# A change to a kernel

A Trainium2 kernel in raw Bass. Each change is traced through the code before it is run; then its result is given, and at the end why.

## The inputs

From the reference program:

~~~python
kernel_name = 'mk_macaron_d2_jaxref_r8_de8af8'
~~~

The reference program's inputs, by name, type and shape:

~~~text
L0_attn_xq: float32 [8, 512, 128]
L0_attn_time_mix_k: float32 [1, 1, 128]
L0_attn_time_mix_v: float32 [1, 1, 128]
L0_attn_time_mix_r: float32 [1, 1, 128]
L0_attn_time_mix_g: float32 [1, 1, 128]
L0_attn_time_decay: float32 [16]
L0_attn_time_faaaa: float32 [16]
L0_attn_W_r: float32 [128, 128]
L0_attn_W_k: float32 [128, 128]
L0_attn_W_v: float32 [128, 128]
L0_attn_W_g: float32 [128, 128]
L0_attn_W_o: float32 [128, 128]
L0_attn_ln_w: float32 [128]
L0_attn_ln_b: float32 [128]
L0_ffn_w_router: float32 [128, 8]
L0_ffn_w_gating: float32 [128, 8]
L0_ffn_w_gate: float32 [8, 128, 512]
L0_ffn_w_up: float32 [8, 128, 512]
L0_ffn_w_down: float32 [8, 512, 128]
L1_attn_w_qkv: float32 [3, 16, 8, 128]
L1_attn_w_o: float32 [128, 128]
L1_ffn_router_w: float32 [8, 128]
L1_ffn_router_b: float32 [8]
L1_ffn_expert_w: float32 [8, 128, 128]
L1_ffn_expert_b: float32 [8, 128]
~~~

## The kernel

This version passes the check below. Parts that the changes do not touch are left out, as marked.

~~~python
from contextlib import ExitStack
import concourse.bass as bass
import numpy as np
from concourse import mybir
F32 = mybir.dt.float32
F16 = mybir.dt.float16
BF16 = mybir.dt.bfloat16
ALU = mybir.AluOpType
ACT = mybir.ActivationFunctionType
AX_X = mybir.AxisListType.X
ds = bass.ds
P = 128
# ... lines 13 to 24 left out
NB, S, C = 8, 512, 128
SUB = S // P
NS = NB * SUB
E, F = 8, 512
# ... lines 29 to 35 left out
CHUNKS = E * FC
AHEAD = 3
HSLOTS = 4
LEAD = 2 * SUB
# ... lines 40 to 57 left out
def build(nc, x, ffn_router, ffn_w, lin, col, bias, con, half, big, out):
    with ExitStack() as ctx:
        def sb(name, cols, dt=F32):
            return ctx.enter_context(nc.sbuf_tensor(name, [P, cols], dt))
        def sem(name):
            return ctx.enter_context(nc.semaphore(name))
# ... lines 64 to 66 left out
        x_tok = sb("x_tok", NS * C)
# ... lines 68 to 161 left out
        e_prob = [carve(SUB) for _ in range(2)]
        e_out = [carve(S, F16) for _ in range(2)]
        e_pick = carve(S)
# ... lines 165 to 205 left out
        def stack_tile(t, odd, g, rows=slice(0, P), a=0, n=S):
# ... lines 207 to 210 left out
        def sub(t, s, n=1):
            return t[:, ds(s * P, n * P)]
# ... lines 213 to 221 left out
        def xseq(t, b, before=0):
# ... lines 223 to 229 left out
        s_x = [sem(n) for n in ("x_loaded_first", "x_loaded_second", "x_loaded_rest")]
        s_fr = sem("ffn_router_loaded")
        s_con1, s_con = sem("first_consts_loaded"), sem("other_consts_loaded")
        s_lin = sem("other_weights_loaded")
        s_wraw = [sem(f"ffn_w_loaded{q}") for q in range(2)]
        s_pool_const = sem("pool_consts_set")
        s_bz = sem("bias_rows_cleared")
        s_frhi, s_frlo, s_whi, s_wlo = sem("router_hi"), sem("router_lo"), sem("ffn_w_hi"), sem("ffn_w_lo")
        s_bn, s_mv, s_var, s_rstd, s_xn, s_xT, s_xhi, s_xlo = [sem(n) for n in (
            "bn_stats_done", "mean_var_done", "var_ready", "rstd_ready", "x_norm_ready", "xT_in_psum",
            "x_hi_ready", "x_lo_ready")]
        s_lg, s_lgs, s_exp, s_cw, s_cwin = [sem(n) for n in (
            "logits_in_psum", "logits_shifted", "logits_exp", "cw_ready", "cw_in_use")]
        s_rstep = sem("routing_step")
        ROUTE_STEPS = 8
        s_g, s_u, s_s, s_h, s_hhi, s_vlo, s_plo, s_hfree = [sem(n) for n in (
            "gate_in_psum", "up_in_psum", "gate_act_ready", "h_ready", "h_hi_ready", "h_lo_ready_by_vector",
            "h_lo_ready_by_pool", "h_slot_free")]
        s_acc = sem("expert_added")
        s_ewhi, s_ewlo, s_bhi, s_blo = [sem(n) for n in ("e_w_hi", "e_w_lo", "bias_hi", "bias_lo")]
        s_elg, s_esh, s_eexp, s_erec, s_eprob, s_enot, s_eoutp, s_eout = [sem(n) for n in (
            "e_logits_in_psum", "e_logits_shifted", "e_exp", "e_sum_inverse", "e_prob_ready", "e_not_chosen",
            "e_not_chosen_transposed", "e_not_chosen_rows")]
        s_erows_in, s_erows = sem("e_rows_loaded"), sem("e_rows_set")
        s_xres = sem("e_xT_residual_in_psum")
# ... lines 255 to 260 stand in the diff
            plan.append(dict(i=i, kind=kind, n0=i * NS, use=seen[kind], next=PHASES[i + 1:i + 2]))
            seen[kind] += 1
        def splits(f, b):
            return f == 0 and isinstance(b, int) and b == 0
        def next_weights(ph, b):
            return bool(ph["next"]) and isinstance(b, int) and b == NB - 2
# ... lines 267 to 278 left out
        def begin(eng, i):
            if i == 0:
                return
            before = plan[i - 1]
            if before["kind"] == "F":
                eng.wait_ge(s_acc, (before["use"] + 1) * NB * E)
            if before["kind"] == "E":
                eng.wait_ge(s_eadd, (before["use"] + 1) * NS + LEAD)
            if before["kind"] == "R":
                eng.wait_ge(s_rout, NB + 1)
            if before["kind"] == "M":
                eng.wait_ge(s_mout, NB)
        s_rset, s_rexp, s_rwhi, s_rwlo = sem("rwkv_setup"), sem("rwkv_exps"), sem("rwkv_w_hi"), sem("rwkv_w_lo")
        s_rp, s_rhi, s_rlo, s_rdec, s_kp, s_khi, s_klo = [sem(n) for n in (
            "r_in_psum", "r_hi_ready", "r_lo_ready", "r_decay_ready", "k_in_psum", "k_hi_ready", "k_lo_ready")]
        s_y8, s_ysq, s_gvarp, s_gvar, s_grstd, s_gp, s_sg, s_gwide, s_grb, s_yn, s_yg, s_yghi, s_yglo, s_rop, s_rout = [
            sem(n) for n in ("gn_centred", "gn_squares", "gn_var_in_psum", "gn_var_ready",
                             "gn_rstd_ready", "g_in_psum", "silu_g_ready", "gn_rstd_repeated", "gn_rstd_in_psum", "gn_normed",
                             "y_gated", "y_hi_ready", "y_lo_ready", "rwkv_out_in_psum", "rwkv_added")]
        s_kv, s_kw, s_vbyh, s_stp, s_stm, s_state, s_av = [sem(n) for n in (
            "kv_in_psum", "k_weighted", "v_by_head", "state_in_psum", "state_masked", "state_ready", "att_used")]
        s_rrest, s_krest = sem("r_rest_in_psum"), sem("k_rest_in_psum")
        s_rstk = [sem(f"r_stack_loaded{g}") for g in range(NG)]
        s_krstk = [sem(f"k_stack_loaded{g}") for g in range(NG)]
        s_rzero, s_vcen = sem("rwkv_zeros_set"), sem("value_weights_centred")
        s_attp, s_attw = sem("att_in_psum"), sem("att_weighted")
        s_mset, s_mwhi, s_mwlo = sem("attention_setup"), sem("attention_w_hi"), sem("attention_w_lo")
        s_mqp, s_mqhi, s_mqlo, s_mkp, s_mkhi, s_mklo, s_mvp, s_mv_in = [sem(n) for n in (
            "mq_in_psum", "mq_hi_ready", "mq_lo_ready", "mk_in_psum", "mk_hi_ready", "mk_lo_ready", "mv_in_psum", "mv_ready")]
        s_yTp, s_yohi, s_yolo, s_mop, s_mout = [sem(n) for n in (
            "my_transposed", "my_hi_ready", "my_lo_ready", "attention_out_in_psum", "attention_added")]
        s_mqst = [sem(f"mq_stack_loaded{g}") for g in range(NG)]
        s_mkst = [sem(f"mk_stack_loaded{g}") for g in range(NG)]
        s_mmax = [sem(f"max_row_loaded{g}") for g in range(NG)]
        s_mTp, s_mTc, s_yraw, s_ytp, s_drec, s_ytok = [
            sem(n) for n in ("max_transposed", "max_copied", "weighted_values_copied", "weighted_values_transposed",
                             "denominator_rec", "attention_normed")]
        s_p1, s_p1used = sem("scores_by_query_in_psum"), sem("scores_by_query_used")
        s_p2, s_p2exp = sem("scores_by_key_in_psum"), sem("probs_ready")
        s_pmask, s_pvq = sem("probs_masked"), sem("probs_used")
        block = ctx.enter_context(nc.Block())
        PIECES = [[(0, 0)], [(1, 0)], [(2, 0), (3, 2 * P)]]
        TILES = [(i, r, pieces) for i, pieces in enumerate(PIECES) for r in range(HG)]
# ... lines 322 to 327 stand in the diff
            return by(parts[g * GC:(g + 1) * GC, :], PARTS)
        SCORED, USED = KT * NG, 2 * SUB
        @block.sync
        def _(sp):
            def load_x(b):
                sp.dma_start(x_tok[:, b * S:(b + 1) * S], x[:, b * S:(b + 1) * S]).then_inc(s_x[min(b, 2)], 16)
            con_first, half_first = CON["head_mean"][0], HALF["ones"][0]
            load_x(0)
            sp.dma_start(con_sb[:, 0:con_first], con[:, 0:con_first]).then_inc(s_con1, 16)
            sp.dma_start(col_sb[:], col).then_inc(s_con1, 16)
            sp.dma_start(fr_raw[:], ffn_router).then_inc(s_fr, 16)
            sp.dma_start(half_sb[:, 0:half_first], half[:, 0:half_first]).then_inc(s_con1, 16)
            for e in range(E):
                if e >= 2:
                    sp.wait_ge(s_wlo, 3 * (e - 1))
                q = e % 2
                sp.dma_start(raw[:, 3 * F * q:3 * F * (q + 1)], ffn_w[e]).then_inc(s_wraw[q], 16)
# ... lines 345 to 349 left out
            sp.dma_start(con_sb[:, con_first:], con[:, con_first:]).then_inc(s_con, 16)
            sp.dma_start(half_sb[:, half_first:], half[:, half_first:HALF_LOADED]).then_inc(s_con, 16)
            sp.dma_start(big_sb[:], big).then_inc(s_con, 16)
            sp.wait_ge(s_wlo, 3 * E)
            sp.dma_start(raw[:, 0:LIN_N], lin).then_inc(s_lin, 16)
            sp.wait_ge(s_bz, 1)
            sp.dma_start(bias_raw[32:33, :], bias[0:1, :]).then_inc(s_lin, 16)
            sp.dma_start(bias_raw[64:65, :], bias[1:2, :]).then_inc(s_lin, 16)
            sp.wait_ge(s_lin, 48)
            def rwkv():
                sp.wait_ge(s_rzero, SUB + 3)
                def load(b, ready, parts, stack, done):
                    sp.wait_ge(ready, b + 1)
                    if b > 1:
                        sp.wait_ge(s_attp, SUB * (b - 1))
                    for g in range(NG):
                        sp.dma_start(stack_tile(stack, b % 2, g), stack_rows(parts, g)).then_inc(done[g], 16)
# ... lines 367 to 375 left out
            sp.dma_start(e_rows[0:E, :], half[0:E, EXPERT_ROWS:HALF_N]).then_inc(s_erows_in, 16)
            def attention():
                sp.wait_ge(s_mset, 2)
                def q_load(b, g):
                    sp.wait_ge(s_mqlo, b + 1)
                    if b > 1:
                        sp.wait_ge(s_p2, SCORED + KT * (NG * (b - 2) + g + 1))
                    sp.dma_start(q_stack[b % 2][g], stack_rows(q_parts, g)).then_inc(s_mqst[g], 16)
                def k_load(b, g):
                    sp.wait_ge(s_mklo, b + 1)
                    if b > 1:
                        sp.wait_ge(s_p2, SCORED + KT * (NG * (b - 2) + g + 1))
                    sp.dma_start(k_stack[b % 2][g], stack_rows(k_parts, g)).then_inc(s_mkst[g], 16)
                def max_rows(u):
                    b, g = u // NG, u % NG
                    sp.wait_ge(s_mTc, u + 1)
                    sp.dma_start(q_stack[b % 2][g][MAX_ROW:P:HR, :], max_row[0:HG * SUB, :]).then_inc(s_mmax[g], 16)
# ... lines 393 to 396 left out
                for b in range(NB):
# ... lines 398 to 408 left out
                    max_rows(u + 2)
                    max_rows(u + 3)
# ... lines 411 to 420 stand in the diff
                pool.wait_ge(s_var, n + SUB)
                pool.tensor_tensor(ln_rstd[:], ln_var[:], neg_half[:, 0:SUB], ALU.pow).then_inc(s_rstd, SUB)
# ... lines 423 to 430 left out
            def ffn(ph, start, rest):
                f, n0 = ph["use"], ph["n0"]
                r0, c0, q0 = f * NB, f * NB * CHUNKS, f * NB * E
                def exps(r, q):
                    pool.wait_ge(s_lgs, r + 1)
                    c = slice(q * 2 * E, (q + 1) * 2 * E)
                    pool.tensor_tensor(lg_exp[:, c], e_const[:], lg_shift[:, c], ALU.pow).then_inc(s_exp, 1)
# ... lines 438 to 451 left out
                def body(b, last):
                    c = c0 + b * CHUNKS
                    for k in range(CHUNKS):
                        if not (last and k + 2 >= CHUNKS):
                            h_low(c + k + 2, (k + 2) % CHUNKS, opens_late(f, b) and k + 2 < CHUNKS)
                        if opens_late(f, b):
                            rwkv(plan[ph["i"] - 1], k)
                        if not f and next_weights(ph, b) and k % 4 == 0 and 0 < k <= 4 * SUB:
                            pool.memset(v_by_head[k // 4 - 1], 0.0).then_inc(s_rzero, 1)
                        if not f and next_weights(ph, b) and k == 20:
                            for t in (r_parts, kr_parts):
                                pool.memset(t[:, (PARTS - 1) * S:PARTS * S], 0.0).then_inc(s_rzero, 1)
# ... lines 464 to 469 stand in the diff
                            clear_bias()
                        if k == 16 and f and next_weights(ph, b):
# ... lines 472 to 479 left out
            def moe(ph):
                n0, use = ph["n0"], ph["use"]
                t0 = use * NS
                def norm(bx):
                    n = n0 + SUB * bx
                    pool.wait_ge(s_rstd, n + SUB)
                    pool.wait_ge(s_xT, n)
                    for q in range(SUB):
                        ins = pool.tensor_scalar(x_norm[:, q * P:(q + 1) * P], sub(x_tok, SUB * (bx % NB) + q), ln_neg[:, q:q + 1],
                                                 ln_rstd[:, q:q + 1], ALU.add, ALU.mult)
                    ins.then_inc(s_xn, SUB)
                def add(b):
                    pool.wait_ge(s_ez, t0 + SUB * (b + 1) + SUB)
                    pool.tensor_tensor(seq(x_tok, b), seq(x_tok, b), e_z[b % 2], ALU.add).then_inc(s_eadd, SUB)
                if use == 0:
                    begin(pool, ph["i"])
                    pool.memset(q_parts[:, 3 * S:4 * S], 0.0).then_inc(s_mset, 1)
                    pool.memset(k_parts[:, 3 * S:4 * S], M_UP).then_inc(s_mset, 1)
                    for v in v_aug:
                        pool.memset(v, 0.0).then_inc(s_mset, 1)
                    pool.wait_ge(s_mset, 4)
# ... lines 501 to 515 stand in the diff
                    n = n0 + SUB * bx
                    pool.wait_ge(s_rstd, n + SUB)
                    pool.wait_ge(s_xT, n)
                    for q in range(SUB):
                        ins = pool.tensor_scalar(x_norm[:, q * P:(q + 1) * P], sub(x_tok, SUB * (bx % NB) + q), ln_neg[:, q:q + 1],
                                                 ln_rstd[:, q:q + 1], ALU.add, ALU.mult)
                    ins.then_inc(s_xn, SUB)
# ... lines 523 to 533 left out
                last = NB + 2 if ph["next"] else NB
# ... lines 535 to 546 left out
            def attention(ph, start, rest):
# ... lines 548 to 584 left out
        def _(act):
# ... lines 586 to 701 left out
            def moe(ph, start, rest):
                n0, use = ph["n0"], ph["use"]
                t0, b0 = use * NS, use * NB
                prep_at = (6, 5)[use]
                def exps(b):
                    act.wait_ge(s_esh, b + 1)
                    act.activation(e_exp, e_shift, ACT.Exp, scale=W_DOWN).then_inc(s_eexp, 1)
                def weights(b, odd):
                    act.wait_ge(s_erec, b + 1)
                    act.activation(e_prob[odd], e_rec, ACT.Copy, scale=0.5 * W_DOWN).then_inc(s_eprob, 1)
                def others(b, odd, at=4):
                    act.wait_ge(s_eoutp, b + 1)
                    if not isinstance(b, int) or b > 1:
                        act.wait_ge(s_ey, SUB * b - SUB)
                    act.activation(e_out[odd][0:E, :], bank(at)[0:E], ACT.Copy, scale=E_OUT).then_inc(s_eout, 1)
                def weigh(t, b, k, odd):
                    act.wait_ge(s_epick, t + 3)
                    act.wait_ge(s_eprob, b + 1)
                    act.wait_ge(s_eadd, SUB * b + SUB)
                    c = slice(k * P, (k + 1) * P)
                    act.activation(e_z[odd][:, c], e_pick[:, c], ACT.Copy, scale=e_prob[odd][:, k:k + 1]).then_inc(s_ez, 1)
                def prep_xlo(b, bx):
                    act.wait_ge(s_xres, b + 1)
                    act.activation(xseq(x_lo, bx), prep_psum(prep_at), ACT.Copy).then_inc(s_xlo, SUB)
# ... lines 726 to 729 left out
                if use and start:
# ... lines 731 to 739 left out
                    if what in range(SUB):
                        weigh(t0 + SUB * b + what, b0 + b, what, b % 2)
                if not rest:
                    return
                if use == 0:
                    begin(act, ph["i"])
                    others(b0, 0)
                def body(b, odd, prep, more):
# ... lines 748 to 755 stand in the diff
                        if k == 3 and more:
# ... lines 757 to 767 stand in the diff
                    body(0, 0, True, True)
                body(1, 1, True, True)
# ... lines 770 to 772 left out
                body(NB - 2, 0, ph["next"], True)
                body(NB - 1, 1, ph["next"], False)
            def rwkv(ph, early=None, late=None):
# ... lines 776 to 778 left out
                def high(b, at, ready, loaded, parts, done):
# ... lines 780 to 876 left out
            def attention(ph, start, rest):
# ... lines 878 to 893 left out
                def exps(u, g, t):
                    i, r, pieces = TILES[t]
                    w = TILE_W[i]
                    act.wait_ge(s_p2, SCORED + KT * u + t + 1)
                    act.wait_ge(s_pvq, SUB * u + pieces[-1][0] + 1)
                    act.activation(probs[g % 2][i][:, r * w:(r + 1) * w], bank(4 + t % 2, 0, w), ACT.Exp, scale=R_SCALE).then_inc(s_p2exp, 1)
# ... lines 900 to 922 left out
                    return
                begin(act, ph["i"])
# ... lines 925 to 938 stand in the diff
                    if before:
                        values(u - 1)
# ... lines 941 to 1001 left out
                    if prep:
                        prep_xT(n0 + SUB * b + LEAD, (b + 2) % NB, 7)
# ... lines 1004 to 1007 left out
                moe(nxt, (0, 0), False)
                moe(nxt, (0, 1), False)
# ... lines 1010 to 1017 stand in the diff
                    ffn(ph, (1, 2) if ph["i"] == 0 else (), True)
                elif ph["kind"] == "M":
                    attention(ph, 0, True)
# ... lines 1021 to 1025 left out
        def _(dve):
            def prep_bn(n, s):
                for q in range(SUB):
                    ins = dve.bn_stats(ln_stat[:, 6 * q:6 * q + 6], sub(x_tok, s + q))
                ins.then_inc(s_bn, SUB)
                dve.wait_ge(s_bn, n + SUB)
            def prep_aggr(n, negate=False):
                for q in range(SUB):
                    ins = dve.bn_aggr(ln_mv[:, 2 * q:2 * q + 2], ln_stat[:, 6 * q:6 * q + 6])
                ins.then_inc(s_mv, SUB)
                dve.wait_ge(s_mv, n + SUB)
                if negate:
                    dve.tensor_scalar(ln_neg[:], ln_mv[:, 0:2 * SUB:2], -1.0, None, ALU.mult)
                dve.tensor_scalar(ln_var[:], ln_mv[:, 1:2 * SUB:2], LN_EPS, None, ALU.add).then_inc(s_var, SUB)
            def prep_norm(n, s, parts=range(SUB)):
                if parts[0] == 0:
                    dve.wait_ge(s_rstd, n + SUB)
                    dve.wait_ge(s_xT, n)
                for q in parts:
                    ins = dve.tensor_scalar(x_norm[:, q * P:(q + 1) * P], sub(x_tok, s + q), ln_mv[:, 2 * q:2 * q + 1],
                                            ln_rstd[:, q:q + 1], ALU.subtract, ALU.mult)
                if parts[-1] == SUB - 1:
                    ins.then_inc(s_xn, SUB)
# ... lines 1049 to 1053 left out
            def ffn(ph, start, rest):
                f, n0 = ph["use"], ph["n0"]
                r0, c0, q0 = f * NB, f * NB * CHUNKS, f * NB * E
# ... lines 1057 to 1069 left out
                def exp_sums(r):
                    ex = lg_exp.rearrange("p (g s e) -> p g s e", g=SUB, s=2)
                    dve.wait_ge(s_exp, SUB * (r + 1))
                    dve.tensor_reduce(sm_sum, by(lg_exp, 2 * SUB), AX_X, ALU.add).then_inc(s_rstep, 1)
                    dve.tensor_tensor(by(cw_num, SUB), ex[:, :, 0], ex[:, :, 1], ALU.mult).then_inc(s_rstep, 1)
                def cw_sums(r):
# ... lines 1076 to 1078 left out
                    dve.tensor_reduce(cw_sum, by(cw_num, SUB), AX_X, ALU.add).then_inc(s_rstep, 1)
                def cw_divisor(r):
                    step(r, 6)
                    dve.tensor_tensor(cw_den, cw_sum, cw_eps, ALU.add).then_inc(s_rstep, 1)
# ... lines 1083 to 1106 left out
                def add_expert(q, e, b):
                    dve.wait_ge(s_hfree, HSLOTS + FC * (q + 1))
                    dve.wait_ge(s_acc, q)
                    for n in range(SUB):
                        x_sub = x_tok[:, ds(b * S + n * P, P)]
                        ins = dve.scalar_tensor_tensor(x_sub, bank(2 + e % 2, n * P, (n + 1) * P), cw[:, n * E + e:n * E + e + 1], x_sub,
                                                       ALU.mult, ALU.add)
                    ins.then_inc(s_acc, 1)
                def rwkv_rates():
# ... lines 1116 to 1119 left out
                    dve.tensor_scalar(mix_scale[:, 4:8], col_("mix"), -W_UP, W_UP, ALU.mult, ALU.add).then_inc(s_rset, 1)
# ... lines 1121 to 1129 left out
                def rwkv_weights(j, k):
                    if k == 0 and j == 0:
# ... lines 1132 to 1134 left out
                        dve.scalar_tensor_tensor(by(values, H), over(g_var[:, 0:H], H, K), -1.0 / K, by(values, H), ALU.mult, ALU.add).then_inc(s_vcen, 1)
# ... lines 1136 to 1208 left out
                def body(b, last):
# ... lines 1210 to 1213 left out
                    nx = n0 + SUB * b + LEAD
                    bx = (b + 2) % NB if static else b + 2
                    for k in range(CHUNKS):
# ... lines 1217 to 1237 left out
                        if prep and k == 6:
                            if static and b >= NB - 2:
                                dve.wait_ge(s_acc, q0 + E * (bx + 1))
                            prep_bn(nx, SUB * bx)
                        if prep and k == 7:
                            prep_aggr(nx)
                        if prep and k in (10, 11):
# ... lines 1245 to 1250 stand in the diff
                        if splits(f, b) and k % FC == 3 and k < FC * (E - 2):
                            split_weight(2 + k // FC, 2)
# ... lines 1253 to 1271 left out
            def moe(ph, start, rest):
                n0, use = ph["n0"], ph["use"]
                t0, b0 = use * NS, use * NB
                def step(b, k):
                    dve.wait_ge(s_estep, b * E_STEPS + k)
                def route(b):
# ... lines 1278 to 1281 left out
                def select(b):
# ... lines 1283 to 1289 left out
                def invert_sum(b):
                    dve.wait_ge(s_eexp, b + 1)
                    dve.tensor_reduce(e_sum, by(e_exp, SUB), AX_X, ALU.add).then_inc(s_estep, 1)
                    step(b, 4)
                    dve.wait_ge(s_eprob, b)
                    dve.reciprocal(e_rec, e_sum).then_inc(s_erec, 1)
                def pick_expert(t, k):
                    dve.wait_ge(s_ey, t + 1)
# ... lines 1298 to 1303 stand in the diff
                if use == 0 and start:
                    route(b0)
                    select(b0)
                    invert_sum(b0)
                if use and start:
                    b, what = start
                    if what == "route":
                        route(b0 + b)
                    if what == "select":
                        select(b0 + b)
                    if what == "invert":
                        invert_sum(b0 + b)
                    if what == "spread":
                        prep_bn(n0 + SUB * b, SUB * b)
                    if what == "statistics":
                        statistics(b)
                    if what in range(SUB):
                        pick_expert(t0 + SUB * b + what, what)
                if not rest:
# ... lines 1323 to 1335 stand in the diff
                            if b + 3 >= NB:
                                dve.wait_ge(s_eadd, t0 + SUB * (b + 4 - NB) + LEAD)
                            if use:
                                dve.wait_ge(s_mout, b + 4)
# ... lines 1340 to 1346 stand in the diff
                        if k == 3 and more:
                            invert_sum(b0 + b + 1)
            def rwkv(ph, early=None, late=None):
# ... lines 1350 to 1361 left out
                def new_state(b, n, at=KV):
# ... lines 1363 to 1370 left out
                    dve.scalar_tensor_tensor(state[n + 1], state[n], w_chunk, st_new, ALU.mult, ALU.add).then_inc(s_state, 1)
                def weigh(u, n):
                    dve.wait_ge(s_attp, u + 1)
                    dve.wait_ge(s_av, u + 3)
                    dve.tensor_tensor(att[n % 2], psum[:, ATT * BANK:(ATT + HG) * BANK], w_intra, ALU.mult).then_inc(s_attw, 1)
                def variance(b):
                    dve.wait_ge(s_gvarp, b + 1)
                    at, a = gn_set(b)[7]
                    dve.tensor_scalar(gn_set(b)[4], bank(at, a, a + SUB * H), GN_EPS, None, ALU.add).then_inc(s_gvar, 1)
# ... lines 1380 to 1385 left out
                def gated(b):
# ... lines 1387 to 1389 left out
                    dve.scalar_tensor_tensor(y_g, y_n, col_("ln_b"), silu_g, ALU.add, ALU.mult).then_inc(s_yg, 1)
                def add(b):
                    dve.wait_ge(s_rop, b + 1)
                    dve.scalar_tensor_tensor(seq(x_tok, b), bank(gn_set(b)[6]), W_DOWN, seq(x_tok, b), ALU.mult, ALU.add).then_inc(s_rout, 1)
# ... lines 1394 to 1466 left out
            def attention(ph, start, rest):
# ... lines 1468 to 1474 left out
                def maxima(u, g, n):
                    if n == 0 and not (isinstance(u, int) and u < 2):
                        dve.wait_ge(s_mTp, u - 1)
                    dve.wait_ge(s_p1, QT * u + n + 1)
# ... lines 1479 to 1497 left out
                def add(b, at=7):
                    dve.wait_ge(s_mop, b + 2)
                    dve.scalar_tensor_tensor(seq(x_tok, b), bank(at), W_DOWN, seq(x_tok, b), ALU.mult, ALU.add).then_inc(s_mout, 1)
                if start:
                    q_low(0, 5)
# ... lines 1503 to 1513 stand in the diff
                    nx, bx = n0 + SUB * b + LEAD, (b + 2) % NB
                    if prep:
                        prep_bn(nx, SUB * bx)
# ... lines 1517 to 1572 left out
                    if prep:
                        prep_low(nx, bx, 7)
                for b in range(NB):
                    body(b)
                moe(nxt, (0, 1), False)
# ... lines 1578 to 1589 stand in the diff
            for ph in plan:
                if ph["kind"] == "F":
                    ffn(ph, (1, 3, 2) if ph["i"] == 0 else (), True)
                elif ph["kind"] == "M":
                    attention(ph, 0, True)
# ... lines 1595 to 1599 left out
        def _(pe):
# ... lines 1601 to 1606 left out
            def keep_warm(n, at):
                for _ in range(4 * n):
                    pe.matmul(bank(at, 0, P), ident16, ident16, start=True, stop=True)
# ... lines 1610 to 1613 left out
            def ffn(ph, start, rest):
                f, n0 = ph["use"], ph["n0"]
                r0, c0, q0 = f * NB, f * NB * CHUNKS, f * NB * E
                def logits(r, b):
# ... lines 1618 to 1676 left out
                def body(b, last):
                    c, q = c0 + b * CHUNKS, q0 + b * E
                    static = isinstance(b, int)
                    for k in range(CHUNKS):
# ... lines 1681 to 1697 left out
                        if k % FC == 0 and not (static and b == 0 and f == 0 and k < 2 * FC):
                            pe.wait_ge(s_acc, q + k // FC - 1)
# ... lines 1700 to 1712 left out
            def moe(ph, start, rest):
                n0, use = ph["n0"], ph["use"]
                t0, b0 = use * NS, use * NB
# ... lines 1716 to 1720 left out
                def logits(b, s, n):
# ... lines 1722 to 1729 left out
                def products(t, s, k, halves=range(2)):
                    pe.wait_ge(s_epick, t + 1)
                    for half_of in halves:
                        a = half_of * BANK
                        three(bank(2 * (k % 2) + half_of), parts(s), ecols(a, a + BANK), True, False)
                def bias_and_others(b, k, odd):
                    if k == 0:
                        pe.wait_ge(s_eout, b + 1)
                    for half_of in range(2):
                        a = half_of * BANK
                        ins = pe.matmul(bank(2 * (k % 2) + half_of), e_out[odd][:, k * P:(k + 1) * P], bias_w[:, a:a + BANK], start=False, stop=True)
                    ins.then_inc(s_ey, 1)
                def others(b, at=4):
                    pe.wait_ge(s_enot, b + 1)
                    pe.wait_ge(s_eout, b)
                    for k in range(SUB):
                        ins = pe.matmul(bank(at, k * P, (k + 1) * P)[0:E], e_not[:, k * E:(k + 1) * E], ident16, start=True, stop=True)
                    ins.then_inc(s_eoutp, 1)
# ... lines 1748 to 1754 left out
                def residual(n, bx):
                    pe.wait_ge(s_xhi, n + SUB)
                    pe.matmul(prep_psum(prep_at), e_minus, xseq(x_hi, bx), start=False, stop=True, skip_group_check=True).then_inc(s_xres, 1)
# ... lines 1758 to 1762 left out
                if use and start:
# ... lines 1764 to 1770 left out
                    if what in range(2 * SUB):
                        k = what // 2
                        if k < 2:
                            pe.wait_ge(s_p1used, QT * UNITS + 1 + k)
                        products(t0 + SUB * b + k, SUB * b + k, k, (what % 2,))
                    if what in ("bias 0", "bias 1", "bias 2", "bias 3"):
                        bias_and_others(b0 + b, int(what[-1]), b % 2)
# ... lines 1778 to 1802 stand in the diff
                        if k == 3 and more:
# ... lines 1804 to 1811 stand in the diff
                with pe.Fori(1, NB // 2 - 1) as pair:
                    for odd in range(2):
                        body(2 * pair + odd, odd, False, True, True)
                body(NB - 2, 0, False, ph["next"], True)
                body(NB - 1, 1, False, ph["next"], False)
            pe.sem_inc(s_hfree, HSLOTS)
            pe.sem_inc(s_epick, 2)
            pe.sem_inc(s_ez, SUB)
            pe.sem_inc(s_eadd, LEAD)
            for s in (s_rout, s_mop):
                pe.sem_inc(s, 1)
            def rwkv(ph, early=None, late=None):
# ... lines 1824 to 2005 left out
                pe.wait_ge(s_xlo, plan[ph["i"] + 1]["n0"] + LEAD)
                ffn(plan[ph["i"] + 1], (2,), False)
                g_proj(NB - 1)
            def attention(ph, start, rest):
# ... lines 2010 to 2023 left out
                def v_proj(b):
                    pe.wait_ge(s_mTc, NG * (b - 1) + 3 if b else 1)
                    for n in range(SUB):
                        ins = three(bank(7, n * P, (n + 1) * P), [xchunk(t, b, n, 0) for t in (x_hi, x_lo)], wv)
                    ins.then_inc(s_mvp, 1)
                def max_rows(b, g):
                    u = NG * b + g
                    if g == 0 and b > 1:
                        pe.wait_ge(s_mout, b - 1)
                    if g == 1 and b == 0:
                        pe.wait_ge(s_mv_in, 1)
                    if g == 1 and b > 0:
                        pe.wait_ge(s_xlo, n0 + SUB * b + LEAD)
                    if g == 2 and b < NB - 1:
                        pe.wait_ge(s_mklo, b + 2)
                    if g == 3 and b < NB - 1:
                        pe.wait_ge(s_mv_in, b + 2)
                    if (g > 1 and b == NB - 1) or (g == 0 and b == 1):
                        pe.wait_ge(s_mTc, u)
                    if g == 3 and b == NB - 1:
                        pe.wait_ge(s_esh, NB + 1)
                    pe.wait_ge(s_p1used, QT * (u + 1) + 2)
                    pe.transpose(bank(7, 0, P)[0:HG * SUB], neg_max[g % 2], ident).then_inc(s_mTp, 1)
                def head(r):
                    return slice(r * HR, (r + 1) * HR)
                def by_key(u, b, g, t, odd):
                    i, r, pieces = TILES[t]
                    if t == 0:
                        pe.wait_ge(s_mmax[g], 16 * (b + 1))
                    pe.wait_ge(s_p2exp, KT * u + t + 1)
                    for j, at in pieces:
                        ins = pe.matmul(bank(4 + t % 2, at, at + S - j * P), k_stack[odd][g][head(r), j * P:(j + 1) * P], q_stack[odd][g][head(r), j * P:S],
                                        start=True, stop=True)
                    ins.then_inc(s_p2, 1)
                def by_query(u, g, n, odd):
                    first, pieces = query_tile(n)
                    if n == 0:
                        pe.wait_ge(s_mqst[g], 16 * (u // NG + 1))
                        pe.wait_ge(s_mkst[g], 16 * (u // NG + 1))
                    pe.wait_ge(s_p1used, QT * u + n + 1)
                    for m, (i, at) in enumerate(pieces):
                        for x in range(2):
                            rows = head(first + x)
                            pe.matmul(bank(2 * (n % 2) + x, at, at + (i + 1) * P), q_stack[odd][g][rows, i * P:(i + 1) * P], k_stack[odd][g][rows, 0:(i + 1) * P],
                                      start=m == 0, stop=False, skip_group_check=True)
                def causal(u, n):
                    for i, at in query_tile(n)[1]:
                        for x in range(2):
                            ins = pe.matmul(bank(2 * (n % 2) + x, at + i * P, at + (i + 1) * P), ident_b, keys_after,
                                            start=False, stop=True, skip_group_check=True)
                    ins.then_inc(s_p1, 1)
# ... lines 2075 to 2108 left out
                if start == 1:
                    for c, n in ((s_p1used, 2), (s_p2exp, 2), (s_p2, SCORED), (s_pvq, USED)):
                        pe.sem_inc(c, n)
# ... lines 2112 to 2119 stand in the diff
                    out_proj(NB - 1, 6)
# ... lines 2121 to 2152 stand in the diff
                    by_key(u, b, 0, 4, odd)
                    if before:
                        weighted_values(u - 1, b - 1, 3, 1 - odd, 3)
                    by_key(u, b, 0, 5, odd)
                    by_query(u + 2, 2, 2, odd)
                    causal(u + 2, 2)
                    by_query(u + 2, 2, 3, odd)
# ... lines 2160 to 2278 left out
                    if more:
                        causal(u + 5, 2)
                        max_rows(b + 1, 0)
                    else:
                        moe(nxt, (0, 1), False)
                        pe.wait_ge(s_mout, NB - 1)
                        moe(nxt, (0, "others"), False)
                    by_key(u + 3, b, 3, 6, odd)
                    if more:
# ... lines 2288 to 2295 stand in the diff
                        by_query(u + 5, 1, 4, 1 - odd)
                    by_key(u + 3, b, 3, 9, odd)
# ... lines 2298 to 2303 stand in the diff
                    if more:
                        by_query(u + 5, 1, 5, 1 - odd)
                    by_key(u + 3, b, 3, 10, odd)
                    by_key(u + 3, b, 3, 11, odd)
                    if more:
                        causal(u + 5, 5)
# ... lines 2310 to 2312 left out
                moe(nxt, (0, "bias 1"), False)
                for j in range(2):
                    weighted_values(UNITS - 1, NB - 1, NG - 1, 1, j)
# ... lines 2316 to 2324 stand in the diff
                transpose_values(UNITS - 1)
                pe.wait_ge(s_p2exp, KT * UNITS + 2)
                moe(nxt, (2, "turn x"), False)
                moe(nxt, (1, "others"), False)
            for ph in plan:
# ... lines 2330 to 2364 left out
    after = np.where(c[None, :] > c[:, None], NEG_BIG, 0.0)
    big = np.concatenate([np.eye(P), after, after.T], axis=1)
    return (np.concatenate([con[n] for n in CON], axis=1), np.concatenate([half[n] for n in HALF], axis=1), big.astype(mybir.dt.np(BF16)))
def lay_out(v):
# ... lines 2369 to 2380 left out
    bias = np.concatenate([v["L1_ffn_expert_b"].reshape(E * C), v["L1_ffn_router_b"]])
    return dict(x=x, ffn_router=np.concatenate([v["L0_ffn_w_router"], v["L0_ffn_w_gating"]], axis=1),
                ffn_w=np.concatenate([v["L0_ffn_w_gate"], v["L0_ffn_w_up"], down], axis=2),
                lin=np.concatenate([lin[n] for n in LIN], axis=1), col=np.concatenate([col[n] for n in COL], axis=1),
                bias=np.stack([bias, bias]), con=con, half=half, big=big)
# ... lines 2386 to 2397 left out
~~~

## The check

Each version is built for the chip and then run in the instruction-level simulator with its race detector on. The run must end, and the outputs must be finite and agree with the reference within bounds. A version can fail by a data race, a semaphore race, a deadlock, NaN or inf, wrong values, a read of memory that it has not written, or a refusal by the build. The simulator fills memory that was never written with NaN and refuses most reads of bytes that still belong to an earlier tile. The race detector takes semaphore waits and drains, with what follows from them, as order. Queue order serves between TensorE's matmuls and transposes, except in the row-tile case below; on another engine it does not order a compute instruction's write after an earlier compute instruction's read, whatever the distance. It also counts as data races, when nothing orders them, two engines on one PSUM bank and 32-partition quadrant, reads included; two matmuls from different row tiles of one tiling mode into one bank and quadrant; and two Pool instructions in which different Q7 cores both read or both write the same 16 partitions, the cores being counted from each operand's start partition. A wait on an engine's compute instruction covers its earlier compute instructions. Most reads of SBUF or PSUM bytes last written under another tensor's name are refused, padding included.

## Change 1, to the kernel above

~~~diff
--- before.py
+++ after.py
@@ -255,6 +255,7 @@
         s_estep = sem("e_routing_step")
         E_STEPS = 4
         s_ey, s_epick, s_ez, s_eadd = [sem(n) for n in ("e_experts_in_psum", "e_expert_picked", "e_weighted", "e_added")]
+        s_elast = sem("last_batch_added")
         s_st = sem("stored")
         plan, seen = [], dict(F=0, E=0, R=0, M=0)
         for i, kind in enumerate(PHASES):
@@ -322,6 +323,7 @@
         KT = len(TILES)
         UNITS = NB * NG
         QT = 6
+        OPENED = 4
         def query_tile(n):
             return (2, 0)[n % 2], ([(3, 0)], [(2, 0), (0, 3 * P)], [(1, 0)])[n // 2]
         def stack_rows(parts, g):
@@ -411,10 +413,13 @@
                     if more:
                         max_rows(u + 4)
             attention()
-            for b in range(NB):
+            for b in range(NB - 1):
                 sp.wait_ge(s_eadd, plan[-1]["use"] * NS + SUB * (b + 1) + LEAD)
                 sp.dma_start(out[:, b * S:(b + 1) * S], x_tok[:, b * S:(b + 1) * S]).then_inc(s_st, 16)
-            sp.wait_ge(s_st, 16 * NB)
+            for s in range(SUB * (NB - 1), NS):
+                sp.wait_ge(s_elast, s - SUB * (NB - 1) + 1)
+                sp.dma_start(out[:, s * P:(s + 1) * P], sub(x_tok, s)).then_inc(s_st, 16)
+            sp.wait_ge(s_st, 16 * (NB - 1 + SUB))
         @block.gpsimd
         def _(pool):
             def prep_rstd(n):
@@ -464,6 +469,8 @@
                             pool.tensor_scalar(minus, ident16, -W_UP, None, ALU.mult).then_inc(s_rzero, 1)
                         if k == 9 and (not isinstance(b, int) or b < NB - 2 or ph["next"]):
                             prep_rstd(n0 + SUB * b + LEAD)
+                        if k == 22 and last and ph["next"] == ("E",):
+                            prep_rstd(n0 + SUB * b + LEAD + SUB)
                         if k in (7, 11, 15, 19) and not last:
                             exps(r0 + b + 1, k // 4 - 1)
                         if k == 24 and splits(f, b):
@@ -501,15 +508,17 @@
                     for v in v_aug:
                         pool.memset(by(v, SUB * H)[:, :, K:2 * K], 1.0).then_inc(s_mset, 1)
                 last = NB + 2 if ph["next"] else NB
-                prep_rstd(n0 + LEAD)
-                norm(2)
+                if use:
+                    prep_rstd(n0 + LEAD)
+                    norm(2)
                 for b in range(NB):
                     if b:
                         add(b - 1)
                     if b + 3 < last:
                         prep_rstd(n0 + SUB * (b + 3))
                         norm(b + 3)
-                add(NB - 1)
+                if use == 0:
+                    add(NB - 1)
             def rwkv(ph, late=None):
                 n0 = ph["n0"]
                 def norm(bx):
@@ -748,8 +757,8 @@
                     bx = (b + 2) % NB if isinstance(b, int) else b + 2
                     for k in range(SUB):
                         if use and isinstance(b, int) and b == 1 and k == 0:
+                            prep_xlo(b0, LEAD // SUB)
                             attention(plan[ph["i"] - 1], 3, False)
-                            prep_xlo(b0, LEAD // SUB)
                             weights(b0 + 1, 1)
                         if k == 2 and prep:
                             prep_xT(n0 + SUB * b + LEAD, bx, prep_at)
@@ -757,11 +766,12 @@
                             others(b0 + b + 1, 1 - odd)
                         if k == 3 and prep:
                             prep_xlo(b0 + b, bx)
-                        weigh(t0 + SUB * b + k, b0 + b, k, odd)
+                        if k == 0 and not more and ph["next"] == ("M",):
+                            attention(plan[ph["i"] + 1], 1, False)
+                        if more or use == 0:
+                            weigh(t0 + SUB * b + k, b0 + b, k, odd)
                         if k == 0 and more:
                             exps(b0 + b + 1)
-                        if k == 1 and not more and ph["next"] == ("M",):
-                            attention(plan[ph["i"] + 1], 1, False)
                     if more:
                         weights(b0 + b + 1, 1 - odd)
                 if use == 0:
@@ -925,14 +935,14 @@
                 nxt = plan[ph["i"] + 1]
                 act.wait_ge(s_mset, 6)
                 max_copy(0, None)
+                for t in range(OPENED):
+                    exps(0, 0, t)
                 v_copy(0, 0)
                 def body(b):
                     odd, u, before, more = b % 2, NG * b, b > 0, b < NB - 1
                     prep = b < NB - 2 or ph["next"]
-                    exps(u, 0, 0)
-                    exps(u, 0, 1)
-                    exps(u, 0, 2)
-                    exps(u, 0, 3)
+                    for t in range(0 if before else OPENED, 4):
+                        exps(u, 0, t)
                     exps(u, 0, 4)
                     max_copy(u + 1, (b, 1))
                     exps(u, 0, 5)
@@ -1010,8 +1020,8 @@
                 values(UNITS - 1)
                 moe(nxt, (0, 2), False)
                 moe(nxt, (1, "exps"), False)
+                moe(nxt, (2, "x high"), False)
                 moe(nxt, (0, 3), False)
-                moe(nxt, (2, "x high"), False)
                 moe(nxt, (1, "others"), False)
             for ph in plan:
                 if ph["kind"] == "F":
@@ -1245,6 +1255,14 @@
                             prep_norm(nx, SUB * bx, range(2 * (k - 10), 2 * (k - 10) + 2))
                         if prep and k == 18:
                             prep_low(nx, bx, 4)
+                        if last and ph["next"] == ("E",):
+                            if k == 20:
+                                dve.wait_ge(s_acc, q0 + E * (LEAD // SUB + 1))
+                                prep_bn(nx + SUB, LEAD)
+                            if k == 21:
+                                prep_aggr(nx + SUB)
+                            if k in (24, 25):
+                                prep_norm(nx + SUB, LEAD, range(2 * (k - 24), 2 * (k - 24) + 2))
                         if splits(f, b) and k % FC == 0 and k < FC * (E - 2):
                             split_weight(2 + k // FC, 0)
                             split_weight(2 + k // FC, 1)
@@ -1298,6 +1316,11 @@
                     dve.wait_ge(s_ez, t + 1)
                     experts = psum[:, 2 * (k % 2) * BANK:2 * (k % 2 + 1) * BANK]
                     dve.tensor_reduce(e_pick[:, k * P:(k + 1) * P], experts.rearrange("p (e c) -> p c e", e=E), AX_X, ALU.max).then_inc(s_epick, 1)
+                def add_picked(b, k):
+                    dve.wait_ge(s_epick, t0 + SUB * b + k + 3)
+                    dve.wait_ge(s_eprob, b0 + b + 1)
+                    x_sub = sub(x_tok, SUB * b + k)
+                    dve.scalar_tensor_tensor(x_sub, e_pick[:, k * P:(k + 1) * P], e_prob[b % 2][:, k:k + 1], x_sub, ALU.mult, ALU.add).then_inc(s_elast, 1)
                 def statistics(bx):
                     dve.wait_ge(s_xn, n0 + SUB * bx)
                     prep_aggr(n0 + SUB * bx, True)
@@ -1323,13 +1346,14 @@
                     return
                 if use == 0:
                     begin(dve, ph["i"])
-                    prep_bn(n0 + LEAD, LEAD)
-                    statistics(2)
                 last = NB + 2 if ph["next"] else NB
                 for b in range(use, NB):
                     more = b < NB - 1
                     for k in range(SUB):
-                        pick_expert(t0 + b * SUB + k, k)
+                        if not (use and b == 1 and k == 0):
+                            pick_expert(t0 + b * SUB + k, k)
+                        if use and not more:
+                            add_picked(b, k)
                         if k == 0 and more:
                             route(b0 + b + 1)
                         if k == 0 and b + 3 < last:
@@ -1340,7 +1364,7 @@
                             prep_bn(n0 + SUB * (b + 3), SUB * ((b + 3) % NB))
                         if k == 1 and more:
                             select(b0 + b + 1)
-                        if k == 1 and not more and ph["next"] == ("M",):
+                        if k == 0 and not more and ph["next"] == ("M",):
                             attention(plan[ph["i"] + 1], 1, False)
                         if k == 2 and b + 3 < last:
                             statistics(b + 3)
@@ -1503,11 +1527,11 @@
                     k_low(0, 4)
                 if not rest:
                     return
-                begin(dve, ph["i"])
                 nxt = plan[ph["i"] + 1]
                 for u in range(2):
                     for n in range(QT):
                         maxima(u, u, n)
+                begin(dve, ph["i"])
                 def body(b):
                     odd, u, before, more = b % 2, NG * b, b > 0, b < NB - 1
                     prep = b < NB - 2 or ph["next"]
@@ -1578,12 +1602,13 @@
                 moe(nxt, (2, "spread"), False)
                 moe(nxt, (2, "statistics"), False)
                 moe(nxt, (0, 2), False)
+                moe(nxt, (1, "route"), False)
+                moe(nxt, (1, "select"), False)
                 moe(nxt, (0, 3), False)
-                moe(nxt, (1, "route"), False)
                 normalise(UNITS - 1, NB - 1, NG - 1, 1)
-                moe(nxt, (1, "select"), False)
                 moe(nxt, (3, "spread"), False)
                 out_low(NB - 1, 6)
+                moe(nxt, (1, 0), False)
                 moe(nxt, (1, "invert"), False)
                 moe(nxt, (3, "statistics"), False)
                 add(NB - 1, 6)
@@ -1778,25 +1803,27 @@
                 if not rest:
                     return
                 if use == 0:
+                    others(b0)
+                    pe.wait_ge(s_acc, 2 * NB * E - 1)
+                    products(t0 + 1, 1, 1, (0,))
+                    bias_and_others(b0, 0, 0)
                     begin(pe, ph["i"])
-                    products(t0 + 1, 1, 1)
-                    others(b0)
-                    for k in range(2):
-                        bias_and_others(b0, k, 0)
+                    products(t0 + 1, 1, 1, (1,))
+                    bias_and_others(b0, 1, 0)
                 def body(b, odd, first, prep, more):
                     nx, sx = n0 + SUB * b + LEAD, SUB * b + LEAD
                     for k in range(SUB):
                         if not (first and k < 2):
                             products(t0 + b * SUB + k, b * SUB + k, k)
                             if use and isinstance(b, int) and b == 1 and k == 0:
+                                residual(n0 + LEAD, LEAD // SUB)
                                 attention(plan[ph["i"] - 1], 3, False)
-                                residual(n0 + LEAD, LEAD // SUB)
                             if use and isinstance(b, int) and b == 1 and k == 1:
                                 attention(plan[ph["i"] - 1], 4, False)
                             bias_and_others(b0 + b, k, odd)
                         if k == (1 if first else 0) and more:
                             logits(b0 + b + 1, sx - SUB, nx)
-                        if k == 1 and not more and ph["next"] == ("M",):
+                        if k == 0 and not more and ph["next"] == ("M",):
                             attention(plan[ph["i"] + 1], 1, False)
                         if k == 2 and prep:
                             turn(nx)
@@ -1804,8 +1831,6 @@
                             others(b0 + b + 1)
                         if k == 3 and prep:
                             residual(nx, (b + 2) % NB if isinstance(b, int) else b + 2)
-                        if k == 3 and not more and ph["next"] == ("M",):
-                            attention(plan[ph["i"] + 1], 2, False)
                 if use == 0:
                     body(0, 0, True, True, True)
                 body(1, 1, False, True, True)
@@ -2112,8 +2137,6 @@
                     pe.wait_ge(s_mwlo, 1)
                     q_proj(0, 5)
                     k_proj(0, 4)
-                if start == 2:
-                    keep_warm(4, 7)
                 if start == 3:
                     transpose_out(NB - 1, 1, 6)
                 if start == 4:
@@ -2121,32 +2144,48 @@
                 if not rest:
                     return
                 nxt = plan[ph["i"] + 1]
-                pe.wait_ge(s_epick, NS + 2)
+                for n in range(2):
+                    pe.wait_ge(s_epick, NS + 1 + n)
+                    by_query(0, 0, n, 0)
+                    causal(0, n)
                 pe.wait_ge(s_xlo, n0 + LEAD)
-                for u in range(2):
-                    for n in range(QT):
-                        by_query(u, u, n, 0)
-                        causal(u, n)
-                        keep_warm(1, 6)
-                        if u == 1 and n == 1:
-                            max_rows(0, 0)
-                        if u == 1 and n == 4:
-                            v_proj(0)
+                for n in range(2, QT):
+                    by_query(0, 0, n, 0)
+                    causal(0, n)
+                    keep_warm(1, 6)
+                by_query(1, 1, 0, 0)
+                causal(1, 0)
+                keep_warm(1, 6)
+                max_rows(0, 0)
+                for n in range(1, 4):
+                    by_query(1, 1, n, 0)
+                    causal(1, n)
+                    keep_warm(1, 6)
+                for t in range(2):
+                    by_key(0, 0, 0, t, 0)
+                by_query(1, 1, 4, 0)
+                causal(1, 4)
+                for t in range(2, OPENED):
+                    by_key(0, 0, 0, t, 0)
+                v_proj(0)
+                by_query(1, 1, 5, 0)
+                causal(1, 5)
                 def body(b):
                     odd, u, before, more = b % 2, NG * b, b > 0, b < NB - 1
                     prep = b < NB - 2 or ph["next"]
                     if before:
                         weighted_values(u - 1, b - 1, 3, 1 - odd, 0)
                     by_query(u + 2, 2, 0, odd)
-                    by_key(u, b, 0, 0, odd)
-                    by_key(u, b, 0, 1, odd)
                     if before:
+                        by_key(u, b, 0, 0, odd)
+                        by_key(u, b, 0, 1, odd)
                         weighted_values(u - 1, b - 1, 3, 1 - odd, 1)
                     causal(u + 2, 0)
                     max_rows(b, 1)
                     by_query(u + 2, 2, 1, odd)
-                    by_key(u, b, 0, 2, odd)
-                    by_key(u, b, 0, 3, odd)
+                    if before:
+                        by_key(u, b, 0, 2, odd)
+                        by_key(u, b, 0, 3, odd)
                     causal(u + 2, 1)
                     if before:
                         weighted_values(u - 1, b - 1, 3, 1 - odd, 2)
@@ -2288,8 +2327,6 @@
                         by_query(u + 5, 1, 3, 1 - odd)
                         causal(u + 5, 3)
                     by_key(u + 3, b, 3, 7, odd)
-                    if not more:
-                        moe(nxt, (0, "bias 0"), False)
                     transpose_values(u + 2)
                     by_key(u + 3, b, 3, 8, odd)
                     if more:
@@ -2298,6 +2335,7 @@
                     if more:
                         causal(u + 5, 4)
                     else:
+                        moe(nxt, (0, "bias 0"), False)
                         moe(nxt, (0, 2), False)
                     if prep:
                         prep_xT_of(b)
@@ -2316,9 +2354,9 @@
                 moe(nxt, (0, 4), False)
                 moe(nxt, (0, 5), False)
                 moe(nxt, (0, "bias 2"), False)
+                moe(nxt, (1, "logits"), False)
                 for j in range(2, SUB):
                     weighted_values(UNITS - 1, NB - 1, NG - 1, 1, j)
-                moe(nxt, (1, "logits"), False)
                 moe(nxt, (0, 6), False)
                 moe(nxt, (0, 7), False)
                 moe(nxt, (0, "bias 3"), False)
~~~

### Trace

1. The hunks in order.
 - New semaphore `s_elast`; new constant `OPENED = 4`.
 - sync: stores of batches 0..6 stay on `s_eadd`; the last batch goes out as four `P`-column stores on `s_elast` 1..4; final wait `16 * (NB - 1 + SUB)`.
 - Pool ffn: at k == 22 of the last body before an E phase, an extra `prep_rstd`. Pool moe: first rstd/norm only if `use`; last `add` only if use 0.
 - ACT moe: `prep_xlo` moves before `attention(...,3)`; last-batch `weigh` dropped for use 1; next attention start at k 0. ACT attention: four `exps` hoisted before `v_copy(0, 0)`; "x high" before `(0, 3)`.
 - DVE ffn: bn, aggr and norm for batch 2 at k 20..25. DVE moe: `add_picked`; `pick_expert` of (1,0) moves to the attention tail; `begin` in attention moves after the maxima.
 - PE moe: entry order; residual before `attention 3`; `start == 2` removed. PE attention: new opening; "bias 0" and logits moved.

2. Stores. Batches 0..6 wait `s_eadd >= NS + 4*(b+1) + 8`: NS = 32, b = 6 gives 68. PE adds `LEAD` = 8; Pool adds 4 per batch; phase 0 gives 32, phase 1 batches 0..6 give 28; 8+32+28 = 68. That meets the wait. `s_elast` takes one increment per `add_picked`, k = 0..3, so the final values 1..4 match s - 28 + 1. `s_st` totals 16*11 = 176. Closed.

3. `add_picked(7, k)` with t0 = 32: `s_epick >= 32+28+k+3`. PE seeds 2, and picks through t = 60+k give 2+61+k = 63+k, the value asked for. It waits on the pick just issued by DVE itself. `s_eprob >= b0+b+1` = 16: `weights(b0+b+1)` for b = 6 makes the sixteenth. `e_prob[b % 2]` is slot 1, the slot `weights(.., 1 - odd)` writes with odd 0.
 - Scalar pointer: `e_prob` is F32 from `carve(SUB)`; `e_pick` F32; `x_sub` written in place. Scale 0.5*W_DOWN is as in `weigh`. Legal on DVE.
 - The last x_tok writers of batch 7 before: Pool add of phase 0 (`s_eadd`) and DVE attention `add` (same engine, `s_mout`). `e_pick` for t = 60 is ordered after attention through PE logits of x_norm. The DVE attention `add(7)` precedes on the same queue; is there a wait between that write and this read? `begin(dve)` only covers use 0. The passing loop has `dve.wait_ge(s_mout, b + 4)` when `b + 3 < last`, last = NB for use 1; b = 4 waits 8. With PE seeding `s_mop` one, `s_mout` goes to 8 by add(7). Covered.

4. Without the last `weigh`, `s_ez` stops at 8's seed short. `pick_expert` waits `s_ez >= t + 1`: t = 63 asks 64. Supply: seed `SUB` = 4, phase 0 adds 32, phase 1 batches 0..6 add 28, total 64. Exactly met. `e_pick[:, k]` at t reuses the column read by `weigh(t-4)`: weigh number t-3, plus 4 = t+1. Closed. `s_ey`/`e_out` waits for b = 15: `others` waits `s_ey` only. PE `products` waits `s_epick >= t+1`, t = 63: 64, supplied. Pool `add` waits `s_ez >= t0 + 4(b+1)+4`, b = 6: 64. Closed.

5. `pick_expert(t0 + 4, 0)` moved to `moe(nxt, (1, 0), False)` on DVE: `what in range(SUB)` with b = 1, what = 0 picks t = 36. It waits `s_ey >= 37`, so PE must have issued products and bias for (1,0). Where does PE issue those? In `body(1, 1, ...)`, after the attention tail, k == 0: `products(t0+4, 4, 0)`, `residual`, `attention(..., 3)`, `attention(..., 4)` at k 1, with `bias_and_others(b0+1, 0, 1)` after `residual` and `attention 3`.
 - DVE order: `out_low(NB - 1, 6)`, then `(1, 0)`, `invert`, `statistics`, `add(NB - 1, 6)`.
 - `bias_and_others(9, 0, 1)` waits `s_eout >= 10`: ACT `others` for (1) is issued in ACT's tail; it waits `s_eoutp >= 10` from PE's `(1, "others")` and `s_ey >= 4*9-4` = 32. Fine.
 - `attention(..., 3)` on PE is `transpose_out(NB - 1, 1, 6)`, which feeds `out_low` on DVE through ACT's `attention 3`. Before `(1,0)`, DVE does `out_low`, needing ACT `attention 3` and PE `transpose_out`. PE runs `products`, `residual`, `transpose_out`.

6. Does `residual` precede something it needs from DVE later? `residual(n0 + 8, 2)` waits `s_xhi >= n + 4`, from ACT `(2, "x high")`, which is in ACT's tail after PE `(2, "turn x")`. `turn` needs `s_xn` of batch 2, which Pool norm(2) gives from DVE `(2, "statistics")`, early. ACT's `prep_xlo` then follows, before `attention 3`; it waits `s_xres`. `products(36)` waits `s_epick >= 37`: seed 2 plus picks through t = 34 (35 picks) gives 37. Those are DVE `(0, 2)`, before `(0, 3)`. No ring: PE products → residual → ACT xlo → PE transpose → ACT 3 → DVE out_low → bias → pick. Does `transpose_out` wait for `normalise`, which DVE issues before `out_low`? The order holds. Then `weights(b0 + 1, 1)` on ACT follows `attention 3` and needs DVE `invert`, now after `(1,0)`, which needs PE bias only. Closed.

7. ACT "x high" before `(0, 3)` `weigh`: it waits PE `turn x`, issued after `moe(nxt,(0,7))`, "bias 3", `transpose_values(UNITS - 1)`, and `wait_ge(s_p2exp, KT*UNITS + 2)`. Those need: products(35) `s_epick >= 36`, i.e. pick t = 33; bias. ACT is past all exps by then. `weigh 3` delayed holds pick t = 39 only. And DVE `(1, "select")` before `(0, 3)`: it needs PE `(1, "logits")`, moved ahead of `weighted_values`, and their earlier waits: `bias 2` of t = 34 precedes logits on PE; DVE `(0, 2)` then `route(1)`. Closed as far as printed.

8. PE use-0 entry. `wait_ge(s_acc, 2*NB*E - 1)` = 127, then `products(t0+1, 1, 1, (0,))` writes banks 2 and `bias_and_others(b0, 0, 0)` banks 0 and 1. The last two `add_expert` read `bank(2 + e % 2)`: e = 6 reads bank 2, e = 7 reads bank 3. After 127 bank 2 is free, and `begin` waits 128 before half 1 into bank 3. `others(b0)` writes bank 4 before any wait but `s_enot`; bank 4 is also `prep_low(nx, bx, 4)` at k 18. `s_enot` comes from DVE `select(b0)`, whose issue point `(1, 3, 2)`-like lies in omitted lines; previously `others` followed `begin`. ACT's own `others(b0, 0)` waits `begin`. FFN's other use of bank 4 is in left-out lines, but with `use == 0 and start` route, select and invert run on DVE in a left-out order.

9. The second entry: batch 2 norm moved into the DVE FFN. `nx` for b = 7 is n0 + 28 + 8; `prep_bn(nx + SUB, LEAD)` waits counts nx + 4 + 4 in `s_bn`. With ph i's n0 and E's n0' = n0 + 32, nx + 4 = n0' + 8, batch 2. `bx` = 1 at b = 7, so `q0 + E*3` waits batch 2's last add. `ph["next"]` is `PHASES[i+1:i+2]`; compared with `("E",)`, as existing code does with `("M",)`, so PHASES is a tuple. `prep_norm` waits `s_xT >= n`, i.e. n0'+8: batch 1's transposes, done before `prep_low` at k 18. Pool `prep_rstd` at k 22 waits `s_var`. In moe use 0 Pool loop starts `b + 3 = 3`; DVE `statistics(3)` waits `s_xn >= n0 + 12`, supplied by the FFN norm. The scale of `ln_neg` is untouched, as DVE `prep_norm` uses `ln_mv` with subtract. ln_stat and ln_mv are free by then: `s_xn` of batch 1 precedes `s_xT`. Closed.

10. Attention opening. PE `by_query(0,0,n)` uses banks 0, 1 (n = 0) and 2, 3 (n = 1). Waiting `s_epick >= 33` covers pick t = 30 (banks 0, 1), `34` covers t = 31 (banks 2, 3). Right. `by_key(0,0,0,t)` uses banks 4 and 5; earlier holders: `k_proj(0, 4)`, `q_proj(0, 5)`, evacuated before `s_mqst`/`s_mkst`, and `by_key` t = 0 waits `s_mmax[0] >= 16`, needing `max_rows(0, 0)`, `max_copy(0)` on ACT, sync. ACT does `max_copy(0)` then exps 0..3 then `v_copy`. `v_proj(0)` waits `s_mTc >= 1`. `exps` waits `s_pvq >= pieces + 1`, seeded USED = 8. `by_key` t = 2 waits `s_p2exp >= 3`: seed 2 plus exp 0. No ring. Later `by_query(1,1,4)` waits maxima `s_p1used`, on DVE alone. DVE maxima before `begin`: same-engine only; `begin` waits Pool's adds, and it still precedes `add`. DVE `neg_max` buffers, ACT `max_copy` closed by `s_mTp`.

11. Removed `start == 2` and `k == 3` `keep_warm(4, 7)`: warming only. "bias 0" deferred to after `causal`/before `(0, 2)`: it increments `s_ey` to 33 for DVE `(0, 0)`; `products(34)` in banks 0, 1 waits `s_epick >= 35`, hence that pick, so "bias 0" must come before, as printed. Start 1 earlier at k == 0: `q_proj(0,5)`, `k_proj(0,4)` after `bias_and_others(.., 0)`; bank 4 `others` for b = 7 was copied by ACT, `s_eout >= b + 1` waited at k = 0. Bank 5 or `prep_at` 6 differ. ACT's start moved ahead of `weigh` k 0, DVE's after the first pick; `q_low` waits ACT. Closed.

12. Weighing. Counts in steps 2 to 5 meet exactly, and the moved orders form no ring. The riskiest new access is `others(b0)` into bank 4 ahead of `begin`; the printed line that orders it is `pe.wait_ge(s_enot, b + 1)`, on work DVE issues from route, and the FFN's other readers of that bank are in left-out lines. The products into bank 2 close with `s_acc` 127. The forecast is a pass, with the hidden FFN bank use as the residue.

Verdict before the run: it passes the check (chance of passing: 73 in 100).

### Result

The version passed the check. It also gave the right result on a Trainium2 chip.

## Why change 1 passed

A near version failed with a semaphore race:

~~~text
SemaphoreRace: DVE (I-10560) increments semaphore 157:e_added from 71 to 72 and is not ordered after SP (I-434)'s wait for it >= 64, which can be met by Pool (I-1672) (incremented it to 64) and also by this update: on hardware the wait may pass after either.
~~~

From that version to this one:

~~~diff
--- before.py
+++ after.py
@@ -256,4 +256,5 @@
         E_STEPS = 4
         s_ey, s_epick, s_ez, s_eadd = [sem(n) for n in ("e_experts_in_psum", "e_expert_picked", "e_weighted", "e_added")]
+        s_elast = sem("last_batch_added")
         s_st = sem("stored")
         plan, seen = [], dict(F=0, E=0, R=0, M=0)
@@ -417,5 +418,5 @@
                 sp.dma_start(out[:, b * S:(b + 1) * S], x_tok[:, b * S:(b + 1) * S]).then_inc(s_st, 16)
             for s in range(SUB * (NB - 1), NS):
-                sp.wait_ge(s_eadd, plan[-1]["use"] * NS + s + 1 + LEAD)
+                sp.wait_ge(s_elast, s - SUB * (NB - 1) + 1)
                 sp.dma_start(out[:, s * P:(s + 1) * P], sub(x_tok, s)).then_inc(s_st, 16)
             sp.wait_ge(s_st, 16 * (NB - 1 + SUB))
@@ -1320,5 +1321,5 @@
                     dve.wait_ge(s_eprob, b0 + b + 1)
                     x_sub = sub(x_tok, SUB * b + k)
-                    dve.scalar_tensor_tensor(x_sub, e_pick[:, k * P:(k + 1) * P], e_prob[b % 2][:, k:k + 1], x_sub, ALU.mult, ALU.add).then_inc(s_eadd, 1)
+                    dve.scalar_tensor_tensor(x_sub, e_pick[:, k * P:(k + 1) * P], e_prob[b % 2][:, k:k + 1], x_sub, ALU.mult, ALU.add).then_inc(s_elast, 1)
                 def statistics(bx):
                     dve.wait_ge(s_xn, n0 + SUB * bx)
~~~

The riskiest place is the hand-over of the last batch from Pool's `add` to DVE's `add_picked`. `s_eadd` starts with `LEAD` = 8 from PE. Pool raises it by 32 in the first expert phase and by 28 for batches 0 to 6 of the second, to 68. SP's waits for those batches end at 64 (batch 5) and 68 (batch 6).

In the near version DVE also raised `s_eadd`, four times by 1. Its `pick_expert` for t = 60 to 63 needs `s_ez` 61 to 64, so the `weigh` calls of batch 6. These wait `act.wait_ge(s_eadd, SUB * b + SUB)`, with b = 14 a count of 60. No printed line makes DVE wait for Pool's step to 64. Four DVE steps could lift 60 to 64, letting SP store batch 5 before Pool adds it. That order was not run. The message names the pair: SP's wait for 64, met by Pool, against DVE's step from 71 to 72.

The deciding rule, which the check only names as a semaphore race and the message shows at work, is that an increment which a wait did not count, and which could meet it in place of a counted one, must be ordered after that wait or after the increments that it counted. Here `.then_inc(s_elast, 1)` and `sp.wait_ge(s_elast, s - SUB * (NB - 1) + 1)` give DVE its own count, 1 to 4. Only DVE raises it, and each addition waits for the DVE pick issued just before it, which comes after the earlier additions and so covers them.

The trace in hindsight. The forecast was right. Step 2 decided it in part: it counted 68 for Pool and 1 to 4 for `s_elast`, but not why a second engine may not raise `s_eadd` without such an order.

Step 4, "stops at 8's seed short": `s_ez` ends at 64 instead of 68, short by 4; the seed is `SUB` = 4. Step 4, "`others` waits `s_ey` only": it also has `act.wait_ge(s_eoutp, b + 1)`. Step 6, "which needs PE bias only": the pick of t = 36 also waits for `s_ez` 37, which the `weigh` of t = 32 supplies. Step 7, "holds pick t = 39 only": Pool's `add(0)` of the second phase waits `s_ez` 32 + 4 + 4 = 40 too, which the `weigh` of t = 35 supplies.

Steps 5, 6, 8, 9, 10 and 11 lean on left-out lines. The pass settles step 8's doubt over bank 4 for the checker, and no ring appeared.

To carry over. When part of a batch's work moves to another engine, check whether its increments go to a semaphore that the old engine still raises, and whether an earlier wait could be met by the new increments before the old engine's.
